# A change to a kernel

A Trainium2 kernel in raw Bass. Each change is traced through the code before it is run; then its result is given, and at the end why.

## The inputs

From the reference program:

~~~python
kernel_name = 'mk_flamingo_gated_d2_seqx_r8_10b4d6'
~~~

The reference program's inputs, by name, type and shape:

~~~text
x: float32 [4, 256, 256]
ctx_1024: float32 [4, 1601, 128]
mask_BxS2_bf1: bool [4, 1601]
g_xattn: float32 [2]
g_ffn: float32 [2]
L0_xattn_Wq: float32 [256, 256]
L0_xattn_bq: float32 [256]
L0_xattn_Wk: float32 [128, 256]
L0_xattn_bk: float32 [256]
L0_xattn_Wv: float32 [128, 256]
L0_xattn_bv: float32 [256]
L0_xattn_Wkv_dca: float32 [128, 512]
L0_xattn_bkv_dca: float32 [512]
L0_xattn_qn_w: float32 [16]
L0_xattn_qn_b: float32 [16]
L0_xattn_kn_w: float32 [16]
L0_xattn_kn_b: float32 [16]
L0_xattn_kn_dca_w: float32 [16]
L0_xattn_kn_dca_b: float32 [16]
L0_xattn_Wo: float32 [256, 256]
L0_xattn_bo: float32 [256]
L0_ffn_sw1: float32 [128, 256]
L0_ffn_swg: float32 [128, 256]
L0_ffn_sw2: float32 [256, 128]
L0_ffn_rw1: float32 [16, 128, 64]
L0_ffn_rwg: float32 [16, 128, 64]
L0_ffn_rw2: float32 [16, 64, 128]
L0_ffn_Wg: float32 [16, 256]
L0_ffn_Wdown: float32 [64, 256]
L0_ffn_Wup: float32 [256, 64]
L0_ffn_biases: float32 [16]
L1_xattn_Wq: float32 [256, 2048]
L1_xattn_Wk: float32 [128, 1024]
L1_xattn_Wv: float32 [128, 1024]
L1_xattn_Wo: float32 [2048, 256]
L1_ffn_W_up: float32 [1024, 256]
L1_ffn_W_gate: float32 [1024, 256]
L1_ffn_W_down: float32 [256, 1024]
~~~

## The kernel

This version passes the check below. Parts that the changes do not touch are left out, as marked.

~~~python
from contextlib import ExitStack
import concourse.bass as bass
from concourse import mybir
F32 = mybir.dt.float32
BF16 = mybir.dt.bfloat16
U8 = mybir.dt.uint8
ALU = mybir.AluOpType
ACT = mybir.ActivationFunctionType
AX = mybir.AxisListType
B, S, D, KD = 4, 256, 256, 128
PR0 = [1, 1, 1, 2]
FOLD0 = 4
WST = 2
LEAD = 17
MW = 1
QW = 2
LEAD1 = 6
ITEMS1 = 15 + MW + QW
S2, NDCA = 1601, 16
NMAIN = S2 - NDCA
NKT = 13
TAIL = S2 - 12 * 128
TMAIN = NMAIN - 12 * 128
H = 16
NT = B * S // 128
E = 16
SCALE1 = 1.0 / float(128.0 ** 0.5)
NEG = 1e30
INS = ["x", "ctxT", "ctxk", "mrow", "mcol", "mtail", "gates", "wk0", "wv0", "wo0", "bo0", "prm",
       "sw1T", "swgT", "sw2T", "rw1T", "rwgT", "rw2T", "WgT", "WdT", "WuT", "bias_e",
       "wqT1", "wkT1", "wvT1", "wo1", "wup", "wgate", "wdown", "ident", "seld", "rsel"]
class Lane:
    def __init__(self, eng, sem):
        self.eng, self.sem, self.n, self.seen = eng, sem, 0, {}
    def wait(self, *after):
        for t in after:
            if t is None:
                continue
            if isinstance(t, list):
                self.wait(*t)
                continue
            sem, v = t
            if self.seen.get(id(sem), 0) < v:
                self.seen[id(sem)] = v
                self.eng.wait_ge(sem, v)
    def do(self, f, *after, sig=True):
        self.wait(*after)
        ins = f()
        if not sig:
            return None
        self.n += 1
        ins.then_inc(self.sem, 1)
        return (self.sem, self.n)
    def last(self):
        return (self.sem, self.n) if self.n else None
def program(nc, a, out):
    root = ExitStack()
    with root:
        def sem(name):
            return root.enter_context(nc.semaphore(name))
        engines = (("pe", nc.tensor), ("dve", nc.vector), ("act", nc.scalar), ("pool", nc.gpsimd), ("sp", nc.sync))
        pe, dve, act, pool, sp = (Lane(e, sem("s_" + n)) for n, e in engines)
        V, T, A, G = nc.vector, nc.tensor, nc.scalar, nc.gpsimd
        nd = [0]
        arena = root.enter_context(nc.sbuf_tensor("arena", [128, 207 * 256], F32))
        class Region:
            def __init__(self, lo, hi=207 * 1024):
                self.at, self.hi = lo, hi
        keep = Region(0)
        def sb(name, shape, dt=F32, region=keep):
            n = 1
            for v in shape[1:]:
                n *= v
            size = (n * {F32: 4, BF16: 2, U8: 1}[dt] + 63) // 64 * 64
            lo = region.at
            region.at += size
            assert region.at <= region.hi, (name, region.at, region.hi)
            t_ = arena[0:shape[0], lo // 4:(lo + size) // 4]
            if dt != F32:
                t_ = t_.bitcast(dt)
            t_ = t_[:, 0:n]
            if len(shape) > 2:
                ax = "abcde"[:len(shape) - 1]
                t_ = t_.rearrange(f"p ({' '.join(ax)}) -> p {' '.join(ax)}", **dict(zip(ax, shape[1:])))
            return t_
        def load(dst, src, *after, lane=None):
            nd[0] += 1
            s = sem(f"d{nd[0]}")
            lane = lane or sp
            lane.wait(*after)
            eng = nc.sync if lane is sp else nc.gpsimd
            eng.dma_start(dst, src).then_inc(s, 16)
            return (s, 16)
        class Counted:
            def __init__(self, name):
                self.s, self.n = sem(name), 0
            def start(self, dst, src, *after):
                sp.wait(*after)
                self.n += 16
                nc.sync.dma_start(dst, src).then_inc(self.s, 16)
                return (self.s, self.n)
        def mm(out_, lhsT, rhs, *after, start=True, stop=True, sig=True):
            return pe.do(lambda: T.matmul(out_, lhsT, rhs, start=start, stop=stop, skip_group_check=True),
                         *after, sig=sig)
        def tp(out_, in_, idn, *after, sig=True):
            return pe.do(lambda: T.transpose(out_, in_, idn), *after, sig=sig)
        def barrier():
            ts = [l.last() for l in (pe, dve, act, pool)]
            for l in (pe, dve, act, pool, sp):
                l.wait(ts)
        BK = [root.enter_context(nc.psum_tensor(f"BK{i}", [128, 512], F32)) for i in range(8)]
        BANKS = [b_[:, :] for b_ in BK]
        MB = [BK[4], BK[5]]
        MI = BK[7]
        MBf = [None, None]
        x_sb = sb("x_sb", [128, NT, D])
        idn = sb("idn", [128, 128])
        xnT = sb("xnT", [128, 2, B * S])
        gat = sb("gat", [128, 4])
        tg = sb("tg", [128, 4])
        cst = sb("cst", [128, 4])
        bns = sb("bns", [128, NT, 6])
        mv = sb("mv", [128, NT, 2])
        rst = sb("rst", [128, NT])
        rsq = sb("rsq", [128, NT])
        xn = sb("xn", [128, 2, D])
        t_c0 = pool.do(lambda: G.memset(cst[:, 0:1], 1e-5))
        t_c1 = pool.do(lambda: G.memset(cst[:, 1:2], 1e-6))
        xnf = [None]
        def ln_batch(b, hold, key, done):
            sl = slice(2 * b, 2 * b + 2)
            t = None
            for i in (2 * b, 2 * b + 1):
                t1 = dve.do(lambda: V.bn_stats(bns[:, i, :], x_sb[:, i, :]), x_tok[i], xnf[0])
                t = dve.do(lambda: V.bn_aggr(mv[:, i, :], bns[:, i, :]), t1)
            t = act.do(lambda: A.activation(rsq[:, sl], mv[:, sl, 1], ACT.Sqrt, bias=cst[:, 0:1]), t, t_c0)
            yield
            tr = dve.do(lambda: V.reciprocal(rst[:, sl], rsq[:, sl]), t)
            for k, i in enumerate((2 * b, 2 * b + 1)):
                t = dve.do(lambda: V.tensor_scalar(xn[:, k, :], x_sb[:, i, :], mv[:, i, 0:1], rst[:, i:i + 1],
                                                   ALU.subtract, ALU.mult), tr, xnf[0])
            yield
            for k in range(2):
                for c in range(2):
                    j = 2 * c + k
                    t1 = tp(BK[7][:, 128 * j:128 * j + 128], xn[:, k, 128 * c:128 * c + 128], idn[:, :], t, hold[key],
                            t_id, sig=(k + c == 2))
            xnf[0] = t1
            hold[key] = done[b] = act.do(lambda: A.copy(xnT[:, :, 256 * b:256 * b + 256],
                                                        BK[7][:, :].rearrange("p (c n) -> p c n", c=2)), t1)
            yield
        KB = 1024
        base = keep.at
        MN, CT, RAW, W1 = Region(base, 54 * KB), Region(54 * KB, 80 * KB), Region(80 * KB, 107 * KB), Region(107 * KB, 148 * KB)
        F0, CF = Region(148 * KB, 200 * KB), Region(200 * KB)
        L0a, L0b = Region(base, 80 * KB), Region(80 * KB)
        kst0 = sb("kst0", [128, 8, S2], BF16, L0b)
        ctxT = sb("ctxT", [128, 2, S2], F32, L0b)
        kst1 = sb("kst1", [128, 8, S2], BF16, L0b)
        kst = [kst0, kst1]
        va = sb("va", [128, 2, NKT, H, 17], F32, L0a)
        vd = sb("vd", [128, 2, H, 17], F32, L0a)
        kc = sb("kc", [128, NKT + 3, D], F32, L0b)
        wk = sb("wk", [128, 7, D], F32, L0a)
        wv = sb("wv", [128, 4, D], F32, L0a)
        wo = sb("wo", [128, 2, D], F32, L0a)
        bo = sb("bo", [128, D], F32, L0a)
        prm = sb("prm", [128, 12], F32, L0b)
        Q = sb("Q", [128, 2, 8, 512], BF16, L0b)
        sq = sb("sq", [128, 8, D], F32, L0b)
        ss = sb("ss", [128, NKT + 3, H], F32, L0b)
        Xt = sb("Xt", [128, 2, 512], F32, L0b)
        kth = sb("kth", [128, S2], BF16, L0b)
        ktl = sb("ktl", [128, S2], BF16, L0b)
        qth = sb("qth", [128, 512], BF16, L0b)
        qtl = sb("qtl", [128, 512], BF16, L0b)
        rsb = sb("rsb", [128, 4, 4, 128], BF16, L0b)
        NP = 6
        P0 = [sb(f"P0_{i}", [128, 512], F32, L0a) for i in range(NP)]
        mxp = sb("mxp", [128, 2, 8, 4], F32, L0b)
        mmx = sb("mmx", [128, 2, 16], F32, L0b)
        mneg = sb("mneg", [16, 2, 128], BF16, L0b)
        oT = sb("oT", [128, 512], F32, L0b)
        rec = sb("rec", [128, 16], F32, L0a)
        on = sb("on", [128, 16, 16], F32, L0a)
        oc = sb("oc", [128, 2, D], F32, L0b)
        ocT = sb("ocT", [128, 2, S], F32, L0b)
        yo = sb("yo", [128, D], F32, L0a)
        wsum = sb("wsum", [128, 112], F32, L0a)
        rsf = sq[:, :, :].rearrange("p a (b n) -> p (a b) n", n=128)
        t_wk = load(wk[:, :, :], a["wk0"])
        t_ctx = {0: load(ctxT[:, 0, :], a["ctxT"][0])}
        t_wv = load(wv[:, :, :], a["wv0"])
        t_prm = load(prm[:, :], a["prm"])
        xv = a["x"].rearrange("(t p) d -> p t d", p=128)
        x_tok = [load(x_sb[:, 0:2, :], xv[:, 0:2, :])] * 2
        t_id = load(idn[:, :], a["ident"])
        t_g = load(gat[:, :], a["gates"].partition_broadcast(128))
        t_tg = act.do(lambda: A.activation(tg[:, :], gat[:, :], ACT.Tanh), t_g)
        t_rs = load(rsf, a["rsel"])
        t_ctx[1] = load(ctxT[:, 1, :], a["ctxT"][1])
        for b in range(1, B):
            x_tok += [load(x_sb[:, 2 * b:2 * b + 2, :], xv[:, 2 * b:2 * b + 2, :])] * 2
        t_wo = load(wo[:, :, :], a["wo0"])
        t_bo = load(bo[:, :], a["bo0"].partition_broadcast(128))
        t_wkc = []
        for lo, hi in ((0, 2), (2, 7)):
            wk3 = wk[:, lo:hi, :].rearrange("p a (h d) -> p (a h) d", d=16)
            ws = wsum[:, 16 * lo:16 * hi]
            t = dve.do(lambda: V.tensor_reduce(ws, wk3, AX.X, ALU.add), t_wk)
            t_wkc.append(dve.do(lambda: V.scalar_tensor_tensor(
                out=wk3, in0=ws.unsqueeze(2).to_broadcast([128, 16 * (hi - lo), 16]), scalar=-1.0 / 16, in1=wk3,
                op0=ALU.mult, op1=ALU.add), t))
        t_rsb = act.do(lambda: A.copy(rsb[:, :, :, :].rearrange("p a b n -> p (a b) n"), rsf), t_rs)
        t_va = []
        for i in range(2):
            t_va.append(pool.do(lambda: G.memset(va[:, i, 0:12, :, 16:17], 1.0)))
            t = pool.do(lambda: G.memset(va[:, i, 12, :, :], 0.0))
            t_va.append(pool.do(lambda: G.memset(va[0:TMAIN, i, 12, :, 16:17], 1.0), t))
        t_q0 = pool.do(lambda: G.memset(Q[:, :, :, :], 0.0))
        t_ss = pool.do(lambda: G.memset(ss[:, :, :], 16.0))
        t_pv0 = dve.do(lambda: V.memset(BK[6][:, :], 0.0))
        t_vone = []
        for i in range(2):
            t_vone.append(dve.do(lambda: V.tensor_scalar(vd[0:TAIL, i, :, 16:17], va[0:TAIL, i, 0, :, 16:17],
                                                         prm[0:TAIL, 8:9], None, ALU.mult), t_va, t_prm))
        lnx = {}
        def grp(ap):
            return ap.rearrange("p (h d) -> p h d", d=16)
        fr = {"bank": {7: None}, "X": [None, None], "xi": 0, "bi": 0, "sq": [t_rsb, t_rsb], "si": 0, "kt": None, "qt": None,
              "kc": None, "kcq": None, "ss": t_ss, "kst": [None, None], "va": [None, None], "Q": [None, None],
              "ctx": [None, None], "PV": t_pv0}
        ktok, qtok, vtok, rowtok0 = {}, {}, {}, {}
        def prep(b, banks):
            par = b % 2
            if b >= 2:
                t_ctx[b] = load(ctxT[:, par, :], a["ctxT"][b], fr["ctx"][par])
            def bank():
                i = banks[fr["bi"] % len(banks)]
                fr["bi"] += 1
                return i, BK[i], fr["bank"].get(i)
            def stats(lo, hi, n, t):
                k = fr["si"] % 2
                fr["si"] += 1
                s4 = sq[0:n, 4 * k:4 * k + hi - lo, :]
                t1 = act.do(lambda: A.activation(s4, kc[0:n, lo:hi, :], ACT.Square), t, fr["sq"][k])
                yield
                if b == 0:
                    fr["sq"][k] = dve.do(lambda: V.tensor_reduce(
                        ss[0:n, lo:hi, :], s4.rearrange("p k (h d) -> p k h d", d=16), AX.X, ALU.add), t1, fr["ss"])
                    return fr["sq"][k]
                sv = s4.rearrange("p k (h d) -> p (k h) d", d=16)
                for w in (8, 4, 2):
                    t1 = pool.do(lambda: G.tensor_tensor(sv[:, :, 0:w], sv[:, :, 0:w], sv[:, :, w:2 * w], ALU.add), t1)
                fr["sq"][k] = pool.do(lambda: G.tensor_tensor(
                    ss[0:n, lo:hi, :].rearrange("p k h -> p (k h)").unsqueeze(2), sv[:, :, 0:1], sv[:, :, 1:2], ALU.add),
                    t1, fr["ss"])
                return fr["sq"][k]
            def queries():
                yield from ln_batch(b, fr["bank"], 7, lnx)
                for t2 in range(2):
                    i, bk, bf_ = bank()
                    tok = b * S + t2 * 128
                    mm(bk[:, 0:256], xnT[:, 0, tok:tok + 128], wk[:, 2, :], bf_, lnx[b], t_wkc[1], start=True, stop=False, sig=False)
                    t = mm(bk[:, 0:256], xnT[:, 1, tok:tok + 128], wk[:, 3, :], start=False, stop=True)
                    fr["bank"][i] = t = dve.do(lambda: V.tensor_tensor(kc[:, 14 + t2, :], bk[:, 0:256], wk[:, 6, :],
                                                                       ALU.add), t, fr["kcq"])
                    tq0.append(t)
                    yield
            st, tq0 = [], []
            qs = queries()
            for kt in range(NKT + 1):
                n = 128 if kt < 12 else TAIL
                k0 = min(kt, 12) * 128
                w = 1 if kt == NKT else 0
                i, bk, bf_ = bank()
                mm(bk[0:n, 0:256], ctxT[:, par, k0:k0 + n], wk[:, w, :], t_ctx[b], t_wkc[0], bf_, sig=False)
                t = fr["ctx"][par] = mm(bk[0:n, 256:512], ctxT[:, par, k0:k0 + n], wv[:, w, :], t_wv)
                tk = dve.do(lambda: V.tensor_tensor(kc[0:n, kt, :], bk[0:n, 0:256], wk[0:n, 4 + w, :], ALU.add), t, t_wkc[1],
                            fr["kc"])
                if kt < NKT:
                    m = 128 if kt < 12 else TMAIN
                    tv = act.do(lambda: A.copy(va[0:m, par, kt, :, 0:16], grp(bk[0:m, 256:512])), t, t_va,
                                fr["va"][par], tk)
                    fr["bank"][i] = vtok[b] = tv
                else:
                    tv = dve.do(lambda: V.tensor_scalar(vd[0:n, par, :, 0:16], grp(bk[0:n, 256:512]), prm[0:n, 8:9],
                                                        None, ALU.mult), t, t_vone, fr["va"][par], vtok.get(b))
                    fr["bank"][i] = tv
                if kt in (3, 7, 11):
                    st.append((yield from stats(kt - 3, kt + 1, 128, tk)))
                elif kt == NKT:
                    st.append((yield from stats(12, 14, TAIL, tk)))
                yield
                if kt >= 6:
                    next(qs, None)
            vtok[b] = [vtok[b], tv]
            for _ in qs:
                yield
            t = tq0[-1]
            st.append((yield from stats(14, 16, 128, t)))
            for _ in range(WST if b else 1):
                yield
            t = act.do(lambda: A.activation(ss[:, :, :], ss[:, :, :], ACT.Sqrt, scale=1.0 / 16, bias=cst[:, 1:2]), st,
                       t_c1)
            if b:
                yield
            t_r = None
            for lo, hi in ((14, 16), (0, 5), (5, 10), (10, 14)):
                t_r = dve.do(lambda: V.reciprocal(ss[:, lo:hi, :], ss[:, lo:hi, :]), t, t_r)
                yield
            def scaled(lo, hi, n):
                v = kc[0:n, lo:hi, :].rearrange("p k (h d) -> p (k h) d", d=16)
                eng, ob = (pool, G) if b else (dve, V)
                return eng.do(lambda: ob.tensor_tensor(
                    v, v, ss[0:n, lo:hi, :].rearrange("p k h -> p (k h)").unsqueeze(2)
                    .to_broadcast([n, (hi - lo) * 16, 16]), ALU.mult), t_r)
            tq = scaled(14, 16, 128)
            tks = [scaled(0, 4, 128), scaled(4, 8, 128), scaled(8, 12, 128)]
            tke = fr["ss"] = scaled(12, 14, TAIL)
            yield
            def scale_out(bk, i, fill, n, wcol):
                k = fr["xi"] % 2
                fr["xi"] += 1
                fr["bank"][i] = tx = act.do(lambda: A.activation(
                    Xt[:, k, 0:n], bk, ACT.Identity, scale=prm[:, wcol:wcol + 1], bias=prm[:, wcol + 1:wcol + 2]), fill,
                    t_prm, fr["X"][k])
                return k, n, tx
            def split(x_, hi, lo, after):
                k, n, tx = x_
                th = dve.do(lambda: V.tensor_copy(hi, Xt[:, k, 0:n]), tx, after)
                eng, ob = (pool, G) if n > 100 and b else (dve, V)
                fr["X"][k] = eng.do(lambda: ob.tensor_tensor(lo, Xt[:, k, 0:n], hi, ALU.subtract), th)
                return fr["X"][k]
            i, bk, bf_ = bank()
            for j in range(4):
                fill = tp(bk[:, 128 * j:128 * j + 128], kc[:, 14 + j % 2, 128 * (j // 2):128 * (j // 2) + 128], idn[:, :],
                          tq, t_id, bf_, sig=(j == 3))
            fr["kcq"] = fill
            x_ = scale_out(bk[:, :], i, fill, 512, 4)
            yield
            tqs = split(x_, qth[:, :], qtl[:, :], fr["qt"])
            yield
            for hf_ in range(2):
                cs = slice(128 * hf_, 128 * hf_ + 128)
                ht = []
                for c in range(3):
                    i, bk, bf_ = bank()
                    for j in range(4):
                        fill = tp(bk[:, 128 * j:128 * j + 128], kc[:, 4 * c + j, cs], idn[:, :], tks[c], t_id, bf_,
                                  sig=(j == 3))
                    w_ = slice(512 * c, 512 * c + 512)
                    x_ = scale_out(bk[:, :], i, fill, 512, 0)
                    yield
                    ht.append(split(x_, kth[:, w_], ktl[:, w_], fr["kt"]))
                i, bk, bf_ = bank()
                tp(bk[:, 0:TAIL], kc[0:TAIL, 12, cs], idn[0:TAIL, 0:TAIL], tke, bf_)
                fill = fr["kc"] = tp(bk[:, 128:128 + TAIL], kc[0:TAIL, 13, cs], idn[0:TAIL, 0:TAIL])
                xm = scale_out(bk[:, 0:TMAIN], i, fill, TMAIN, 0)
                xd = scale_out(bk[:, 128 + TMAIN:128 + TAIL], i, fill, NDCA, 2)
                yield
                w_ = slice(1536, NMAIN)
                ht.append(split(xm, kth[:, w_], ktl[:, w_], fr["kt"]))
                w_ = slice(NMAIN, S2)
                ht.append(split(xd, kth[:, w_], ktl[:, w_], fr["kt"]))
                yield
                for p in range(4 * hf_, 4 * hf_ + 4):
                    if p % 2 == 0:
                        i, bk, bf_ = bank()
                        for j in range(2):
                            w_ = slice(256 * hf_, 256 * hf_ + 256)
# ... lines 372 to 376 left out
                        act.do(lambda: A.copy(Q[0:64, par, p:p + 2, 0:256],
                                              bk[0:64, :].rearrange("p (a n) -> p a n", a=2)), t, fr["Q"][par], t_q0,
                               sig=False)
                        fr["bank"][i] = qtok[b, p // 2] = act.do(lambda: A.copy(
                            Q[64:128, par, p:p + 2, 256:512], bk[64:128, :].rearrange("p (a n) -> p a n", a=2)))
                        yield
                    two = []
                    for c in range(4):
                        i, bk, bf_ = bank()
                        w_ = slice(512 * c, min(512 * c + 512, S2))
                        n = w_.stop - w_.start
                        mm(bk[:, 0:n], rsb[:, p % 4, 0, :], kth[:, w_], ht, bf_, start=True, stop=False, sig=False)
                        t = mm(bk[:, 0:n], rsb[:, p % 4, 1, :], ktl[:, w_], start=False, stop=True)
                        for lo, hi, col in ([(0, 512, 10)] if c < 3 else [(0, TMAIN, 10), (TMAIN, TAIL, 11)]):
                            o = kst[par][:, p, 512 * c + lo:512 * c + hi]
                            if c == 3 or (c == 1 and p % 2):
                                t1 = dve.do(lambda: V.tensor_scalar(o, bk[:, lo:hi], prm[:, col:col + 1], None,
                                                                    ALU.add), t, fr["kst"][par])
                            else:
                                t1 = act.do(lambda: A.activation(o, bk[:, lo:hi], ACT.Identity,
                                                                 bias=prm[:, col:col + 1]), t, fr["kst"][par])
                        fr["bank"][i] = t1
                        two.append(t1)
                        if c == 3:
                            ktok[b, p] = two
# ... lines 402 to 405 left out
        rowd = [nc.dram_tensor(f"rowd{i}", (16, 128), BF16, kind="Internal").ap() for i in range(2)]
# ... lines 407 to 409 left out
        def max0(b, qd, need):
            gi = 4 * b + qd
            g, par = gi % 2, b % 2
            need(b, 2 * qd + 1)
            last = None
            for u in range(8):
                r, p, q2 = u // 4, 2 * qd + (u // 2) % 2, u % 2
                lhs = Q[:, par, p, 256 * r + 128 * q2:256 * r + 128 * q2 + 128]
                for c in range(3):
                    i = mi[0] % 2
                    mi[0] += 1
                    t = mm(MB[i][:, :], lhs, kst[par][:, p, 512 * c:512 * c + 512], MBf[i], ktok[b, p], qtok[b, qd])
                    last = MBf[i] = dve.do(lambda: V.tensor_reduce(mxp[:, g, u, c:c + 1], MB[i][:, :], AX.X, ALU.max),
                                           t, mpf[g])
                    yield
            for r in range(2):
                i = mi[0] % 2
                mi[0] += 1
                for v in range(4):
                    p, q2 = 2 * qd + v // 2, v % 2
                    t = mm(MB[i][:, TAIL * v:TAIL * v + TAIL],
                           Q[:, par, p, 256 * r + 128 * q2:256 * r + 128 * q2 + 128], kst[par][:, p, 1536:S2], MBf[i],
                           sig=(v == 3))
                mb = MB[i][:, 0:4 * TAIL].rearrange("p (v n) -> p v n", v=4)
                dve.do(lambda: V.tensor_reduce(mxp[:, g, 4 * r:4 * r + 4, 3], mb[:, :, 0:TMAIN], AX.X, ALU.max), t,
                       sig=False)
                last = MBf[i] = dve.do(lambda: V.tensor_reduce(mmx[:, g, 8 * r + 4:8 * r + 8], mb[:, :, TMAIN:TAIL],
                                                               AX.X, ALU.max), mnf[g])
                yield
            tq_ = t
            mpf[g] = t = dve.do(lambda: V.tensor_reduce(
                mmx[:, g, :].rearrange("p (r k v) -> p r k v", r=2, k=2)[:, :, 0, :],
                mxp[:, g, :, :].rearrange("p (r v) c -> p r v c", r=2), AX.X, ALU.max), last)
            yield
            yield
            t = tp(BK[7][0:16, 0:128], mmx[:, g, :], idn[:, :], t, fr["bank"].get(7))
            fr["bank"][7] = t = dve.do(lambda: V.tensor_scalar(mneg[:, g, :], BK[7][0:16, 0:128], -1.0, None, ALU.mult),
                                       t, mnf[g])
            mnf[g] = tw_ = bnc[g].start(rowd[g], mneg[:, g, :], t)
            for r in range(2):
                rowtok0[b, qd] = rows[g].start(
                    Q[64 * r + 48:64 * r + 50, par, 2 * qd:2 * qd + 2, 256 * r:256 * r + 256],
                    rowd[g][8 * r:8 * r + 8, :].rearrange("(k p t) n -> k p (t n)", k=2, p=2), tw_, tq_)
            yield
        S0 = [BK[0], BK[1], BK[2]]
        p0f = [None] * NP
        stc = [0]
        pc = [0]
        hist = []
        def scores0(s_):
            b, qd, kt = s_ // 52, (s_ // 13) % 4, s_ % 13
            n = 128 if kt < 12 else TAIL
            two = []
            for j in range(2):
# ... lines 464 to 466 left out
                t = mm(S0[i][0:n, :], kst[b % 2][:, p, 128 * kt:128 * kt + n], Q[:, b % 2, p, :], rowtok0[b, qd],
                       fr["bank"].get(i))
                k = pc[0] % NP
                pc[0] += 1
                te = act.do(lambda: A.activation(P0[k][0:n, :], S0[i][0:n, :], ACT.Exp, scale=0.25), t, p0f[k])
                fr["bank"][i] = te
                two.append((k, n, te))
            if s_ % 52 == 51:
                fr["kst"][b % 2] = fr["Q"][b % 2] = t
            hist.append(two)
        def value0(s_, between):
            b, qd, kp = s_ // 52, (s_ // 13) % 4, s_ % 13
            for j in range(4):
# ... lines 480 to 482 left out
                w_ = slice(256 * (j % 2), 256 * (j % 2) + 256)
                t = mm(BK[6][32 * j:32 * j + 17, 0:256], va[0:n, b % 2, kp, 4 * qd + j, :], P0[k][0:n, w_], te, vtok[b],
                       fr["PV"], start=(kp == 0), stop=(kp == NKT - 1))
                p0f[k] = t
                if kp == NKT - 1 and j % 2 == 1:
                    for jj in (j - 1, j):
                        w_ = slice(256 * (jj % 2), 256 * (jj % 2) + 256)
                        t = mm(BK[6][32 * jj:32 * jj + 17, 256:512], vd[0:n, b % 2, 4 * qd + jj, :], P0[k][0:n, w_])
                    p0f[k] = t
            if s_ % 52 == 51:
                fr["va"][b % 2] = t
            return t
        t_bv = pool.do(lambda: G.tensor_tensor(wv[:, 2, :], wv[:, 2, :], wv[:, 3, :], ALU.add), t_wv)
        ocf = [None]
        oTf = [None]
        def out0(b, qd, tpv):
            fr["PV"] = t = act.do(lambda: A.copy(oT[:, :], BK[6][:, :]), tpv, oTf[0])
            yield
            MI_ = BK[7]
            for j in range(4):
                t2 = tp(MI_[:, 128 * j:128 * j + 128], oT[:, 128 * j:128 * j + 128], idn[:, :], t, fr["bank"].get(7),
                        sig=(j == 3))
            oTf[0] = t2
            mv_ = MI_[:, :].rearrange("p (g d) -> p g d", d=32)
            tr = dve.do(lambda: V.reciprocal(rec[:, :], mv_[:, :, 16]), t2)
            fr["bank"][7] = tr = dve.do(lambda: V.tensor_tensor(
                on[:, :, :], mv_[:, :, 0:16], rec[:, :].unsqueeze(2).to_broadcast([128, 16, 16]), ALU.mult), tr)
            ov = on[:, :, :].rearrange("p (k t h) d -> p k t (h d)", k=2, t=2)
            os_ = oc[:, :, 64 * qd:64 * qd + 64]
            t = dve.do(lambda: V.tensor_tensor(os_, ov[:, 0, :, :], ov[:, 1, :, :], ALU.add), tr, ocf[0])
            t = dve.do(lambda: V.tensor_tensor(os_, os_, wv[:, 2:3, 64 * qd:64 * qd + 64].to_broadcast([128, 2, 64]),
                                                ALU.add), t, t_bv)
            yield
            if qd < 3:
                return
            for dt in range(2):
                for t2 in range(2):
                    tt = tp(MI_[:, 256 * dt + 128 * t2:256 * dt + 128 * t2 + 128], oc[:, t2, 128 * dt:128 * dt + 128],
                            idn[:, :], t, fr["bank"].get(7), sig=(dt + t2 == 2))
            ocf[0] = tt
            fr["bank"][7] = tc = act.do(lambda: A.copy(ocT[:, :, :].rearrange("p c n -> p (c n)"), MI_[:, :]), tt)
            yield
            for t2 in range(2):
                for dt in range(2):
                    tt = mm(MI_[:, 256 * t2:256 * t2 + 256], ocT[:, dt, 128 * t2:128 * t2 + 128], wo[:, dt, :], tc, t_wo,
                            fr["bank"].get(7), start=(dt == 0), stop=(dt == 1), sig=(dt == 1))
            ty = None
            for t2 in range(2):
                i = 2 * b + t2
                ty = fr["bank"][7] = dve.do(lambda: V.tensor_tensor(yo[:, :], MI_[:, 256 * t2:256 * t2 + 256], bo[:, :],
                                                                    ALU.add), tt, t_bo, ty and x_tok[i - 1])
                x_tok[i] = dve.do(lambda: V.scalar_tensor_tensor(
                    out=x_sb[:, i, :], in0=yo[:, :], scalar=tg[:, 0:1], in1=x_sb[:, i, :], op0=ALU.mult, op1=ALU.add),
                    ty, t_tg, lnx[b])
            yield
        def chain(*gens):
            for g in gens:
                if g is not None:
                    yield from g
        w1 = sb("w1", [128, 2, 2, 128], F32, RAW)
        w2 = sb("w2", [128, D], F32, RAW)
        wg_ = sb("wg_", [128, 2, E], F32, RAW)
        wd_ = sb("wd_", [128, 2, 128], F32, RAW)
        wu_ = sb("wu_", [128, D], F32, RAW)
        be = sb("be", [128, E], F32, RAW)
        rwf = sb("rwf", [128, 2, E * 128], F32, RAW)
        rw2 = sb("rw2", [128, E, 64], F32, RAW)
        amk = sb("amk", [128, 12], F32, RAW)
        seF = sb("seF", [128, 128], F32, RAW)
        def moe_loads(*after):
            sp.wait(*after)
            l_w1 = load(w1[:, :, 0, :], a["sw1T"]), load(w1[:, :, 1, :], a["swgT"])
            l_wd = load(wd_[:, :, :], a["WdT"])
            l_wg = load(wg_[:, :, :], a["WgT"])
            l_be = load(be[:, :], a["bias_e"].partition_broadcast(128))
            l_am = load(amk[:, :], a["prm"])
            l_rw = load(rwf[:, 0, :], a["rw1T"]), load(rwf[:, 1, :], a["rwgT"])
# ... lines 560 to 567 left out
        pr = sb("pr", [128, NT, E], F32, F0)
        pb = sb("pb", [128, NT, E], F32, F0)
        pw = sb("pw", [128, NT, E], F32, F0)
        pw3 = sb("pw3", [128, NT, 4, E], F32, F0)
        m8 = sb("m8", [128, NT, 8], F32, F0)
        sm = sb("sm", [128, NT], F32, F0)
        smr = sb("smr", [128, NT], F32, F0)
        wT = sb("wT", [128, B * S], BF16, F0)
        xlX = sb("xlX", [128, 512], F32, F0)
        xlH = sb("xlH", [128, 512], BF16, F0)
        xl = sb("xl", [128, 2, 512], BF16, F0)
        rr = sb("rr", [128, 2, 512], F32, F0)
        r2 = sb("r2", [128, 2, 512], F32, F0)
        rwl = sb("rwl", [128, 2, E * 128], BF16, F0)
        tt_ = sb("tt_", [128, 2, 512], F32, F0)
        hh = sb("hh", [128, 3, 512], F32, F0)
        def router_parts(l_rw):
            old = [pe.last(), act.last(), dve.last()]
            t_rh = pool.do(lambda: G.tensor_copy(rwh[:, :, :], rwf[:, :, :]), *l_rw, old)
            return t_rh, pool.do(lambda: G.tensor_tensor(rwl[:, :, :], rwf[:, :, :], rwh[:, :, :], ALU.subtract), t_rh)
        preps = {0: prep(0, [0, 1, 2, 3, 7])}
        def need(b, p):
            while (b, p) not in ktok:
                next(preps[b])
        LAG0 = 2
        NS0 = 16 * NKT
        mxs = chain(*[max0(g // 4, g % 4, need) for g in range(16)])
        og, nmx, ln0 = iter(()), [0], {}
        def maxima(half):
            while nmx[0] * 26 < (2 * (s_ + LEAD) + half) * 29:
                next(mxs, None)
                nmx[0] += 1
        for s_ in range(-LEAD, NS0 + LAG0):
            kt = s_ % 13
            b, qd = s_ // 52, (s_ // 13) % 4
            if s_ >= 0 and s_ < NS0:
                while (b, qd) not in rowtok0:
                    next(mxs)
                    nmx[0] += 1
                if kt == 0 and qd == 0:
                    for _ in preps[b]:
                        pass
                    if b == B - 1:
                        lf = moe_loads(fr["kst"][0], fr["ctx"][0])
                        t_rh, t_rl = router_parts(lf[5])
                    if b + 1 < B:
                        preps[b + 1] = prep(b + 1, [3, 7])
                scores0(s_)
                for _ in range(PR0[s_ % 4]):
# ... lines 617 to 621 left out
            maxima(1)
            if LAG0 <= s_:
                t = value0(s_ - LAG0, lambda: maxima(2))
                sv = s_ - LAG0
                if sv % 13 == 12:
                    for _ in og:
                        pass
                    bv, qv = sv // 52, (sv // 13) % 4
                    og = chain(out0(bv, qv, t), ln_batch(bv, fr["bank"], 7, ln0) if qv == 3 else None)
                    next(og)
                else:
                    next(og, None)
            maxima(2)
# ... lines 635 to 655 left out
        def fold(hs):
            for h in hs:
                for dt in range(2):
                    mm(BANKS[7][:, 128 * dt:128 * dt + 128], wq1[:, h, 128 * dt:128 * dt + 128], wk1[:, h // 2, :], l_wq,
                       l_wk, bf[7], sig=False)
                t = mm(BANKS[7][:, 256:512], wv1[:, h // 2, :], wo1[:, h, :], l_wv, l_wo)
                act.do(lambda: A.copy(M1[:, :, h, :], BANKS[7][:, 0:256].rearrange("p (c n) -> p c n", c=2)), t)
                bf[7] = act.do(lambda: A.copy(N1[:, h, :], BANKS[7][:, 256:512]))
                yield
        def context():
            t_ct = {}
            lc = {0: load(ctf[0], a["ctxT"][0])}
            for b in range(B):
                if b + 1 < B:
                    lc[b + 1] = load(ctf[(b + 1) % 2], a["ctxT"][b + 1], t_ct.get(b - 1), t_rl)
                for _ in range(4):
                    yield
                th = dve.do(lambda: V.tensor_copy(cth[:, b, :], ctf[b % 2]), lc[b])
                t_ct[b] = pool.do(lambda: G.tensor_tensor(ctl[:, b, :], ctf[b % 2], cth[:, b, :], ALU.subtract), th)
                yield
        t_sel = dve.do(lambda: V.tensor_copy(sel[:, :, :], seF[:, 0:E].unsqueeze(2).to_broadcast([128, E, 128])), l_sel)
        for i in range(NT):
            for c in range(2):
                t = mm(BANKS[6][:, 16 * i:16 * i + 16], xnT[:, c, 128 * i:128 * i + 128], wg_[:, c, :], l_wg, ln0[i // 2],
                       start=(c == 0), stop=(c == 1), sig=(c == 1 and i == NT - 1))
        lg = BANKS[6][:, 0:NT * E].rearrange("p (t e) -> p t e", e=E)
        tpr = act.do(lambda: A.activation(pr[:, :, :], lg, ACT.Sigmoid), t)
# ... lines 683 to 685 left out
        t = dve.do(lambda: V.tensor_tensor(pb[:, :, :], pr[:, :, :], be[:, :].unsqueeze(1).to_broadcast([128, NT, E]),
                                           ALU.add), tpr, l_be)
        side = fold(range(H))
        t8 = [dve.do(lambda: V.max(m8[:, i, :], pb[:, i, :]), t) for i in range(NT)]
        HX = {"rr": [None, None], "hh": [None] * 3}
        t_xl, t_hs, xlf = [None, None], [None, None], None
        for ch in range(2):
# ... lines 693 to 696 left out
            for m in (1, 0):
# ... lines 698 to 700 left out
                if m == 1:
                    tr = tm
            bf[kb + 2] = t = act.do(lambda: A.copy(xlX[:, :], BANKS[kb + 2]), t, xlf)
            bf[kb + 1] = tr = act.do(lambda: A.activation(r2[:, ch, :], BANKS[kb + 1], ACT.Relu), tr)
            t = dve.do(lambda: V.tensor_copy(xlH[:, :], xlX[:, :]), t)
            t_xl[ch] = xlf = dve.do(lambda: V.scalar_tensor_tensor(
                out=xl[:, ch, :], in0=xlH[:, :], scalar=amk[:, 9:10], in1=xlX[:, :], op0=ALU.mult, op1=ALU.add), t, l_am)
            bf[kb] = t1 = dve.do(lambda: V.tensor_tensor(tt_[:, ch, :], BANKS[kb], r2[:, ch, :], ALU.mult), tr, tm)
            t_hs[ch] = HX["rr"][ch] = pool.do(lambda: G.tensor_tensor(hsh[:, ch, :], tt_[:, ch, :], r2[:, ch, :],
                                                                      ALU.mult), t1, t_rl)
            if ch == 0:
                t9 = [dve.do(lambda: V.match_replace(pw[:, i, :], m8[:, i, :], pb[:, i, :], -3e38), t8[i])
                      for i in range(NT)]
                t = dve.do(lambda: V.tensor_tensor(pb[:, :, :], pb[:, :, :], pw[:, :, :], ALU.not_equal), t9[-1])
                t = dve.do(lambda: V.tensor_tensor(pr[:, :, :], pb[:, :, :], pr[:, :, :], ALU.mult), t)
                t = dve.do(lambda: V.tensor_reduce(sm[:, :], pr[:, :, :], AX.X, ALU.add), t)
                t = dve.do(lambda: V.reciprocal(smr[:, :], sm[:, :]), t)
                t_pw = dve.do(lambda: V.scalar_tensor_tensor(out=pw[:, :, :], in0=pr[:, :, :], scalar=2.5,
                                                             in1=smr[:, :].unsqueeze(2).to_broadcast([128, NT, E]),
                                                             op0=ALU.mult, op1=ALU.mult), t)
        for _ in range(FOLD0):
            next(side)
        t1 = dve.do(lambda: V.tensor_copy(hb[:, 0, :, :], pw[:, :, :]), t_pw)
        t = dve.do(lambda: V.tensor_copy(pw3[:, :, 0, :], hb[:, 0, :, :]), t1)
        t = dve.do(lambda: V.tensor_tensor(pw[:, :, :], pw[:, :, :], pw3[:, :, 0, :], ALU.subtract), t)
        t = dve.do(lambda: V.tensor_copy(hb[:, 1, :, :], pw[:, :, :]), t)
        t = dve.do(lambda: V.tensor_copy(pw3[:, :, 1, :], hb[:, 1, :, :]), t)
        t = dve.do(lambda: V.tensor_tensor(pw3[:, :, 2, :], pw[:, :, :], pw3[:, :, 1, :], ALU.subtract), t)
        t_wT = [None, None]
        for half in range(2):
            for i in range(4):
                tk = 4 * half + i
                tt = tp(BK[6][0:64, 128 * i:128 * i + 128], pw3[:, tk, :, :].rearrange("p a e -> p (a e)"), idn[:, :],
                        t, t_z3, bf[6], sig=(i == 3))
            bf[6] = t_wT[half] = act.do(lambda: A.copy(wT[0:64, 512 * half:512 * half + 512], BK[6][0:64, :]), tt, t_wz)
        ln1, t_ac = {}, [None, None]
        def up(e, ch):
# ... lines 738 to 745 left out
            tb = mm(BANKS[g3], sel[:, e, :], wT[:, 512 * ch:512 * ch + 512], t_sel, t_wT[ch], t_wz, bf[g3])
            bf[g2] = t1 = act.do(lambda: A.activation(rr[:, k, :], BANKS[g2], ACT.Relu), tg_, HX["rr"][k])
            t2 = act.do(lambda: A.activation(r2[:, k, :], rr[:, k, :], ACT.Square), t1)
            bf[g1] = HX["rr"][k] = t3 = dve.do(lambda: V.tensor_tensor(tt_[:, k, :], BANKS[g1], r2[:, k, :], ALU.mult),
# ... lines 750 to 802 left out
        def values(b):
            lk = [load(ckf[:, 0:12, :], a["ctxk"][b, 0:1536, :].rearrange("(k p) d -> p k d", p=128), l_ck.get(b - 1)),
                  load(ckf[0:TAIL, 12, :], a["ctxk"][b, 1536:S2, :])]
            yield
            tk = []
            for m, lo, hi in ((128, 0, 6), (128, 6, 12), (TAIL, 12, 13)):
                th = act.do(lambda: A.copy(ckh[0:m, b, lo:hi, :], ckf[0:m, lo:hi, :]), lk)
                tk.append(pool.do(lambda: G.tensor_tensor(ckl[0:m, b, lo:hi, :], ckf[0:m, lo:hi, :],
                                                          ckh[0:m, b, lo:hi, :], ALU.subtract), th))
                yield
            l_ck[b] = tk
            yield
# ... lines 815 to 824 left out
        NR = 4
# ... lines 826 to 877 left out
        NG = B * 8
# ... lines 879 to 884 left out
        def mask_load(b):
            mask_tok[b] = dve.do(lambda: V.tensor_scalar(mbc[:, :], mb8[:, :], 1.0, NEG, ALU.subtract, ALU.mult),
                                 l_m8[0], mask_free[0])
            if b + 1 < B:
                l_m8[0] = load(mb8[:, :], a["mrow"][b + 1].partition_broadcast(128), mask_tok[b])
# ... lines 890 to 945 left out
        LAG = 3
# ... lines 947 to 975 left out
        def rest1(s_):
            k, n, th, te, tad = hist[s_]
            if s_ % 13 in (2, 5, 8, 11):
                tl = pool.do(lambda: G.tensor_tensor(Pl[k][0:n, :], P1[k][0:n, :], Ph[k][0:n, :], ALU.subtract), th,
                             phf[k])
            else:
                tl = dve.do(lambda: V.tensor_tensor(Pl[k][0:n, :], P1[k][0:n, :], Ph[k][0:n, :], ALU.subtract), th,
                            phf[k])
            hist[s_][2] = tl
            p1f[k] = [tl, tad]
        def value1(s_):
            g, kp = s_ // NKT, s_ % NKT
            b, par = g // 8, g % 2
            k, n, tl, te, _ = hist[s_]
            mm(PV1[par], ckh[0:n, b, kp, :], Ph[k][0:n, :], tl, l_ck[b], PV1f[par], start=(kp == 0), stop=False,
               sig=False)
            mm(PV1[par], ckl[0:n, b, kp, :], Ph[k][0:n, :], start=False, stop=False, sig=False)
            phf[k] = pvt[g] = mm(PV1[par], ckh[0:n, b, kp, :], Pl[k][0:n, :], start=False, stop=(kp == NKT - 1))
# ... lines 994 to 1037 left out
        NS = NG * NKT
        og, nm1 = iter(()), [0]
        mgs = chain(*[gen(g + n) for g in range(NG) for gen, n in ((max1, 1), (qproj, 2)) if g + n < NG])
        def maxima1(half):
            while nm1[0] * 26 < (2 * (s_ + LEAD1) + half) * ITEMS1:
                next(mgs, None)
                nm1[0] += 1
# ... lines 1045 to 1073 left out
        NF = 3
# ... lines 1075 to 1088 left out
        def halves(ch):
            tok = slice(512 * ch, 512 * ch + 512)
            t = act.do(lambda: A.copy(xh[:, ch, :, :], xnT[:, :, tok]), ln2[2 * ch], ln2[2 * ch + 1])
            t_x2[ch] = t, dve.do(lambda: V.tensor_tensor(xlo[:, ch, :, :], xnT[:, :, tok], xh[:, ch, :, :],
                                                         ALU.subtract), t)
            yield
# ... lines 1095 to 1112 left out
        def rest():
            if not late:
                return
            ch, e, k, t3 = late.pop()
            t4 = act.do(lambda: A.copy(hhi[:, ch, e, :], hf[:, k, :]), t3)
            eng, ob = (pool, G) if e < 6 else (dve, V)
            f1f[k][1] = t5 = eng.do(lambda: ob.tensor_tensor(hlo[:, ch, e, :], hf[:, k, :], hhi[:, ch, e, :],
                                                             ALU.subtract), t4)
            t_h2.setdefault(ch, []).append(t5)
# ... lines 1122 to 1155 left out
def layout(i):
    import numpy as np
    def f(n):
        return np.asarray(i[n])
    def kt(w, c=2):
        return w.reshape(c, 128, -1).transpose(1, 0, 2)
# ... lines 1162 to 1170 left out
    def col(w):
        return np.tile(w, 8)
# ... lines 1173 to 1216 left out
def kernel(**inputs):
# ... lines 1218 to 1223 left out
    for name in INS:
        v = laid[name]
        arrays[f"in_{name}"] = v
        aps[name] = nc.dram_tensor(f"in_{name}", v.shape, _mybir.dt.from_np(v.dtype), kind="ExternalInput").ap()
    out = nc.dram_tensor("out_0", (4, 256, 256), _mybir.dt.float32, kind="ExternalOutput").ap()
# ... lines 1229 to 1232 left out
~~~

## The check

Each version is built for the chip and then run in the instruction-level simulator with its race detector on. The run must end, and the outputs must be finite and agree with the reference within bounds. A version can fail by a data race, a semaphore race, a deadlock, NaN or inf, wrong values, a read of memory that it has not written, or a refusal by the build. The simulator fills memory that was never written with NaN and refuses most reads of bytes that still belong to an earlier tile. The race detector takes semaphore waits and drains, with what follows from them, as order. Queue order serves between TensorE's matmuls and transposes, except in the row-tile case below; on another engine it does not order a compute instruction's write after an earlier compute instruction's read, whatever the distance. It also counts as data races, when nothing orders them, two engines on one PSUM bank and 32-partition quadrant, reads included; two matmuls from different row tiles of one tiling mode into one bank and quadrant; and two Pool instructions in which different Q7 cores both read or both write the same 16 partitions, the cores being counted from each operand's start partition. A wait on an engine's compute instruction covers its earlier compute instructions. Most reads of SBUF or PSUM bytes last written under another tensor's name are refused, padding included.

## Change 1, to the kernel above

~~~diff
--- before.py
+++ after.py
@@ -11,7 +11,9 @@
 PR0 = [1, 1, 1, 2]
 FOLD0 = 4
 WST = 2
-LEAD = 17
+QK = (4, 7, 10, 12, 13)
+LEAD = 19
+SPK = 1
 MW = 1
 QW = 2
 LEAD1 = 6
@@ -175,7 +177,7 @@
         qth = sb("qth", [128, 512], BF16, L0b)
         qtl = sb("qtl", [128, 512], BF16, L0b)
         rsb = sb("rsb", [128, 4, 4, 128], BF16, L0b)
-        NP = 6
+        NP = 8
         P0 = [sb(f"P0_{i}", [128, 512], F32, L0a) for i in range(NP)]
         mxp = sb("mxp", [128, 2, 8, 4], F32, L0b)
         mmx = sb("mmx", [128, 2, 16], F32, L0b)
@@ -185,8 +187,8 @@
         on = sb("on", [128, 16, 16], F32, L0a)
         oc = sb("oc", [128, 2, D], F32, L0b)
         ocT = sb("ocT", [128, 2, S], F32, L0b)
-        yo = sb("yo", [128, D], F32, L0a)
-        wsum = sb("wsum", [128, 112], F32, L0a)
+        yo = wv[:, 3, :]
+        wsum = on[:, 0:7, :].rearrange("p a n -> p (a n)")
         rsf = sq[:, :, :].rearrange("p a (b n) -> p (a b) n", n=128)
         t_wk = load(wk[:, :, :], a["wk0"])
         t_ctx = {0: load(ctxT[:, 0, :], a["ctxT"][0])}
@@ -292,7 +294,7 @@
                 elif kt == NKT:
                     st.append((yield from stats(12, 14, TAIL, tk)))
                 yield
-                if kt >= 6:
+                if kt in QK:
                     next(qs, None)
             vtok[b] = [vtok[b], tv]
             for _ in qs:
@@ -305,20 +307,19 @@
                        t_c1)
             if b:
                 yield
-            t_r = None
-            for lo, hi in ((14, 16), (0, 5), (5, 10), (10, 14)):
-                t_r = dve.do(lambda: V.reciprocal(ss[:, lo:hi, :], ss[:, lo:hi, :]), t, t_r)
-                yield
-            def scaled(lo, hi, n):
+            def scaled(lo, hi, n, t_r):
                 v = kc[0:n, lo:hi, :].rearrange("p k (h d) -> p (k h) d", d=16)
                 eng, ob = (pool, G) if b else (dve, V)
                 return eng.do(lambda: ob.tensor_tensor(
                     v, v, ss[0:n, lo:hi, :].rearrange("p k h -> p (k h)").unsqueeze(2)
                     .to_broadcast([n, (hi - lo) * 16, 16]), ALU.mult), t_r)
-            tq = scaled(14, 16, 128)
-            tks = [scaled(0, 4, 128), scaled(4, 8, 128), scaled(8, 12, 128)]
-            tke = fr["ss"] = scaled(12, 14, TAIL)
-            yield
+            sc_ = []
+            for lo, hi, n in ((14, 16, 128), (0, 4, 128), (4, 8, 128), (8, 12, 128), (12, 14, TAIL)):
+                t_r = dve.do(lambda: V.reciprocal(ss[:, lo:hi, :], ss[:, lo:hi, :]), t)
+                sc_.append(scaled(lo, hi, n, t_r))
+                yield
+            tq, tks, tke = sc_[0], sc_[1:4], sc_[4]
+            fr["ss"] = tke
             def scale_out(bk, i, fill, n, wcol):
                 k = fr["xi"] % 2
                 fr["xi"] += 1
@@ -329,7 +330,7 @@
             def split(x_, hi, lo, after):
                 k, n, tx = x_
                 th = dve.do(lambda: V.tensor_copy(hi, Xt[:, k, 0:n]), tx, after)
-                eng, ob = (pool, G) if n > 100 and b else (dve, V)
+                eng, ob = (pool, G) if n > 100 and (b or k == SPK) else (dve, V)
                 fr["X"][k] = eng.do(lambda: ob.tensor_tensor(lo, Xt[:, k, 0:n], hi, ALU.subtract), th)
                 return fr["X"][k]
             i, bk, bf_ = bank()
@@ -529,10 +530,10 @@
             ty = None
             for t2 in range(2):
                 i = 2 * b + t2
-                ty = fr["bank"][7] = dve.do(lambda: V.tensor_tensor(yo[:, :], MI_[:, 256 * t2:256 * t2 + 256], bo[:, :],
-                                                                    ALU.add), tt, t_bo, ty and x_tok[i - 1])
+                ty = fr["bank"][7] = dve.do(lambda: V.tensor_tensor(yo, MI_[:, 256 * t2:256 * t2 + 256], bo[:, :],
+                                                                    ALU.add), tt, t_bo, t_bv, ty and x_tok[i - 1])
                 x_tok[i] = dve.do(lambda: V.scalar_tensor_tensor(
-                    out=x_sb[:, i, :], in0=yo[:, :], scalar=tg[:, 0:1], in1=x_sb[:, i, :], op0=ALU.mult, op1=ALU.add),
+                    out=x_sb[:, i, :], in0=yo, scalar=tg[:, 0:1], in1=x_sb[:, i, :], op0=ALU.mult, op1=ALU.add),
                     ty, t_tg, lnx[b])
             yield
         def chain(*gens):
@@ -589,7 +590,7 @@
         def need(b, p):
             while (b, p) not in ktok:
                 next(preps[b])
-        LAG0 = 2
+        LAG0 = 3
         NS0 = 16 * NKT
         mxs = chain(*[max0(g // 4, g % 4, need) for g in range(16)])
         og, nmx, ln0 = iter(()), [0], {}
~~~

### Trace

1. Hunks in order.
- Constants: `QK` and `SPK` are added, and `LEAD` goes from 17 to 19.
- `NP` goes from 6 to 8, which adds two 2 KiB `P0` slots in `L0a`.
- `yo` becomes `wv[:, 3, :]` and `wsum` becomes a view of `on`.
- `if kt in QK` moves the times at which `queries()`, and `ln_batch` inside it, advance.
- Reciprocals and `scaled` are interleaved over five `ss`/`kc` ranges, with the `t_r` chain removed.
- `split` may use Pool for b=0 when k==1.
- The `yo` writer gains a wait on `t_bv`.
- `LAG0` goes from 2 to 3.

2. Space in `L0a`, in bytes.
- `keep` holds 8192+512+8192+3·64+192+64+64+64+2048 = 19520.
- Then come va 28288, vd 2176, wk 7168, wv 4096, wo 2048, bo 1024, P0 8·2048 = 16384, rec 64 and on 1024, a sum of 62272.
- The end is 81792 against 81920. It fits with 128 bytes left, so the assert holds.

3. Does `wsum` in `on` collide? `on[:, 0:7, :]` flattened is 112 contiguous floats. The DVE `tensor_reduce` writes them and `scalar_tensor_tensor` reads them at setup. The `on` write in `out0` waits on `tr`, a later DVE token, which covers that read. Closed.

4. Does `yo` in `wv` row 3 collide? The matmuls read rows 0 and 1. Row 3 is read only by the Pool add `t_bv`, after `t_wv`. The first `yo` write now waits on `t_bv`. Within a batch the second write waits on `x_tok[i - 1]`. Across batches, `tt` follows `tc`, which follows transposes that wait on a DVE token later than the last `yo` read. Closed.

5. `P0` slots. Exp at step s takes two of eight slots, last used at s-4. `value0(s-4)` is issued at step s-1, so `p0f[k]` is already the right token. Part of the slot indexing in `value0` is left out, but two slots per step over a lag of 3 needs exactly 8. Closed.

6. Reciprocals. All of them wait on the Sqrt token `t`, their ranges 14:16, 0:4, 4:8, 8:12 and 12:14 are disjoint, and each `scaled` waits on its own `t_r`. `fr["ss"] = tke` is the last token on the engine that scaled. Closed.

7. `split` on Pool for b=0. The subtract waits on `th`, its token goes into `ht` and `fr["X"][k]`, and its operands are SBUF. Closed.

8. `va` under the longer lag. At the first steps of the next batch the pending values read kp 10, 11 and 12, while the new `prep` of the same parity writes kt 0 to 3. Older PE reads are covered because the ACT copy waits on a later PE token `t`. Closed.

9. `LAG0` and `QK` both move users of the shared buffer `xn`. `ln_batch` writes `xn` in its second part, yields, and transposes it in its third. Against earlier reads of `xn` the writer waits only on `xnf[0]`, which is set by an already issued third part. Two such generators are alive: the one in `og` for batch b, and the one in `prep(b+2)`. Can the parts interleave?

10. The `og` side, with L = s_ - 52(b+1).
- The value step sv = 52b+51 now falls at L=2, and `next(og)` runs `out0` to its first yield.
- L=3: reciprocal and `oc`. L=4: `ocT`. L=5: x update. L=6: statistics and Sqrt.
- L=7: the `xn` write. L=8: the transposes of `xn`.
- Under the old lag these last two were at L=6 and L=7.

11. The `prep(b+2)` side. It is created at L=0 and advanced `PR0[s_ % 4]` times per step. The loop body is left out; its head stands before `maxima(1)` and before the `og` advance.
- Cumulative advances are 1,2,3,5,6,7,8,10,11,12,13,15 for L=0..11.
- Yields: kt 0 to 2 give 1 to 3, kt 3 gives 4 and 5, kt 4 gives 6, kt 5 and 6 give 7 and 8, kt 7 gives 9 and 10, kt 8 to 10 give 11 to 13.
- `next(qs)` after kt 4 runs in advance 7, after kt 7 in advance 11, and after kt 10 in advance 14.
- The second part, which writes `xn`, is therefore in advance 11, at L=8. The third is in advance 14, at L=11.
- The old condition `kt >= 6` also put the `xn` write in advance 11. At that time `og` had finished its transposes at L=7.

12. Joined: at L=7 `og` writes `xn` for batch b. At L=8 `prep(b+2)` writes `xn` on DVE with the stale `xnf[0]`. Later in L=8 `og` issues its PE transposes, which wait on the L=7 token. This happens first for b=0, at s_=60 with `prep(2)`.

13. Does something order the PE read after the DVE overwrite?
- The transpose waits on its own `t`, `hold[7]` and `t_id`.
- Each printed `prep` makes 14+2+1+2·22 = 61 `bank()` calls, so `prep(2)` starts at index 122 and kt 8 at 130 takes bank 3. Bank 7 was last released by kt 7, before the overwrite.
- Maxima items: the count is 177 after s_=59, 178 after `maxima(1)` and 179 after the second half at s_=60. These are the 4th and 5th items of group 6. Their matmuls wait on reductions of items 2 and 3, issued by step 59.
- The waits of `value0` are exp tokens from three steps back.

No printed wait carries PE past the prep write, and the prep write does not wait on the transpose. The two accesses are unordered. Were they ordered by a left-out wait, the transposes would put batch 2's normalized rows into batch 0's `xnT`, which is wrong values.

14. `LEAD` 19: the maxima reach batch 1 near s_=33, when `preps[1]` exists, and `need` advances it. No cycle of waits appears.

15. Weighing: space, aliases and slots close. The `xn` overlap between `og` and `prep(2)` does not close, and follows from issue order as printed, save for the left-out body of the `PR0` loop. The forecast is a data race on `xn`, DVE write against PE read, with wrong values as the runner-up.

Verdict before the run: it fails with a data race (chance of passing: 12 in 100).

### Result

The version failed with a data race.

~~~text
RaceCondition: Single-core race (core 0)
WRITE(arena) without proper synchronization with prior op READ(arena) which is PE instruction #912, but this WRITE is only synchronized with PE instructions through #899.
Prior Instruction I-2760 :  PE Matmult wait:S[s_act]>=250 out=[dt.float32@BK7_set:[[512, 128], [1, 128]]] in=[dt.float32@arena_set+2048:[[52992, 128], [1, 128]], dt.float32@arena_set+4368:[[52992, 128], [1, 128]]] start_tensor_calc=True stop_tensor_calc=True is_transpose=True tile_size=(128, 128) tile_position=(0, 0) 
Current Instruction I-2737 : DVE TensorScalarPtr wait:S[s_dve]>=360 out=[dt.float32@arena_set+4368:[[52992, 128], [1, 256]]] in=[dt.float32@arena_set+1024:[[52992, 128], [1, 256]], dt.float32@arena_set+4328:[[52992, 128], [1, 1]], dt.float32@arena_set+4340:[[52992, 128], [1, 1]]] op0=AluOpType.subtract reverse0=False op1=AluOpType.mult reverse1=False apply_transpose=False is_tensor_scalar_addr=False is_scalar_tensor_tensor=False is_tensor_tensor_scan=False negate_second_output=False  update:S[s_dve]++1
~~~

## Trying a fix

Step 12 found it. DVE I-2737 writes `xn` (arena+4368) from x_sb+1024, tile 4, so `prep(2)`; transpose I-2760, PE #912, still reads batch 0's rows there, while DVE is synchronized only through #899. The entry 7 in `QK` sets L=8; the write needs the later `xnf[0]`.

~~~diff
--- before.py
+++ after.py
@@ -12,5 +12,5 @@
 FOLD0 = 4
 WST = 2
-QK = (4, 7, 10, 12, 13)
+QK = (4, 8, 10, 12, 13)
 LEAD = 19
 SPK = 1
~~~

With 8, the `xn` write moves from advance 11 to 12, hence L=9, after the transposes of `og` at L=8 have set `xnf[0]`. `prep(3)` follows the same schedule. The third part stays in advance 14; five entries remain, and `bank()` order and space are unchanged. The margin is one step. A second fault among the left-out users of the new lag or aliases is the main risk. Chance of passing: 83 in 100.

The patched version passed the check.

The run confirms that the `xn` race is gone and that no second fault shows; the patched version was not run on a chip. The patch cures the fault: the `tensor_scalar` of `prep(2)` is issued after the transposes of `og`, so its wait on `xnf[0]` names that read. It moves one entry of `QK` from 7 to 8. That the write then falls at L=9 rests on the left-out body of the `PR0` loop; the pass agrees with it. The protection still rests on the schedule; `ln_batch` itself could keep the two generators apart.

## Why change 1 failed

The rule is in the check's text: a read and a write of the same bytes need an order from semaphore waits, drains or what follows from them. In the code `xnf[0]` names only transposes already issued. In the passing kernel `LAG0 = 2` put the transposes at s_=59, so the write at s_=60 waited on the fresh `xnf[0]`.

The fault is real on a chip: the Trainium skill's page "Trainium Architecture — The Big Picture" says that the engines are independent processors and that unsynchronized concurrent access to the same memory is a real hazard. Batch 2's rows could enter batch 0's `xnT` (not run).

The trace in hindsight. Steps 9 to 13 decided it, and the cause is the one reported. Recounted and right: 81792 bytes, advances 11 and 14, 61 `bank()` calls, maxima counts 177, 178 and 179. One harmless slip, step 8: "the new `prep` of the same parity writes kt 0 to 3". The pending values end at L=2, after three advances, so only kt 0 to 2; its conclusion stands. Steps 11 and 13 rested on the left-out body of the `PR0` loop, and step 5 on left-out slot indexing. The message bears out the collision that rested on the loop; the pass of the patched version, which keeps `LAG0 = 3` and `NP = 8`, supports the space, slot and alias closings.

To carry over. When a pipeline lag or the advance points of a generator change, recount the steps at which two live generators write and read a shared scratch buffer; a free token set only when the reader is issued does not protect a reader not yet issued.
